# Splitting the first graph's adjacency-mask loads around its partition-wide maximum

A Trainium2 kernel in Tile, reviewed for correctness before it was run.

## The reference

~~~python
import numpy as np
import jax
import jax.numpy as jnp
def _softmax(x, axis=-1):
    return jax.nn.softmax(x, axis=axis)
def _gelu(x):
    return jax.nn.gelu(x, approximate=True)
def _silu(x):
    return jax.nn.silu(x)
def _sigmoid(x):
    return jax.nn.sigmoid(x)
def _layernorm(x, axis=-1, eps=1e-5):
    m = jnp.mean(x, axis=axis, keepdims=True)
    v = jnp.var(x, axis=axis, keepdims=True)
    return (x - m) / jnp.sqrt(v + eps)
def _scatter_add(tgt, idx, src, axis=0):
    return tgt.at[idx].add(src)
def _segment_sum(src, seg, n):
    return jax.ops.segment_sum(src, seg, n)
kernel_name = 'mk_adj_resnorm_d4_adj_128_ffbc93'
def setup_inputs(seed: int = 0):
    np.random.seed(seed)
    _w = jnp.asarray
    def _rec_inputs():
        import jax
        import jax.numpy as jnp
        _gk = jax.random.key(seed)
        x = -0.0005207 + 1.001 * jax.random.normal(jax.random.fold_in(_gk, 1), (16, 1024, 128), jnp.float32)
        _a = jax.random.bernoulli(jax.random.fold_in(_gk, 2), 0.03125, (16, 1024, 1024))
        adj = _a.astype(jnp.int32)
        return x, adj
    x, adj = _rec_inputs()
    def _L0_gnn_setup():
        import jax, jax.numpy as jnp
        import numpy as np
        NEG_INF = -1000000000.0
        LEAKY_ALPHA = 0.2
        key = jax.random.key(seed)
        k1, k2, k3, k4 = jax.random.split(key, 4)
        B, N, F, U = (8, 2048, 128, 128)
        X = jax.random.normal(k1, (B, N, F), dtype=jnp.float32)
        A = jax.random.randint(k2, (B, N, N), 0, 2, dtype=jnp.int32)
        W = jax.random.normal(k3, (F, U), dtype=jnp.float32) * 0.1
        a = jax.random.normal(k4, (2 * U, 1), dtype=jnp.float32) * 0.1
        return {'X': X, 'A': A, 'W': W, 'a': a}
    _L0_gnn_all = _L0_gnn_setup()
    _L0_gnn_in = {k: v for k, v in _L0_gnn_all.items() if k in ('W', 'a', )}
    del _L0_gnn_all
    def _L1_gnn_setup():
        import jax, jax.numpy as jnp
        import numpy as np
        B, N = (4, 2048)
        IN_F, OUT_F, H = (128, 128, 8)
        HD = OUT_F // H
        ALPHA = 0.2
        TIME_DECAY = 0.1
        key = jax.random.key(seed)
        k1, k2, k3, k4, k5 = jax.random.split(key, 5)
        node_features = jax.random.normal(k1, (B, N, IN_F), dtype=jnp.float32)
        adj_matrix = jax.random.randint(k2, (B, N, N), 0, 2, dtype=jnp.int32)
        time_matrix = jax.random.uniform(k3, (B, N, N), dtype=jnp.float32)
        def xavier(k, shape, fan_in, fan_out):
            bound = 1.414 * np.sqrt(6.0 / (fan_in + fan_out))
            return jax.random.uniform(k, shape, minval=-bound, maxval=bound, dtype=jnp.float32)
        W = xavier(k4, (H, IN_F, HD), IN_F, HD)
        a = xavier(k5, (H, 2 * HD, 1), 2 * HD, 1)
        return {'node_features': node_features, 'adj_matrix': adj_matrix, 'time_matrix': time_matrix, 'W': W, 'a': a}
    _L1_gnn_all = _L1_gnn_setup()
    _L1_gnn_in = {k: v for k, v in _L1_gnn_all.items() if k in ('W', 'a', )}
    del _L1_gnn_all
    def _L2_gnn_setup():
        import jax, jax.numpy as jnp
        import numpy as np
        NUM_RELATIONS = 8
        INPUT_DIM = 128
        HIDDEN_DIM = 128
        LN_EPS = 1e-05
        key = jax.random.key(seed)
        k0, k1, k2, k3, k4 = jax.random.split(key, 5)
        B, T = (4, 2048)
        node_features = jax.random.normal(k0, (B, T, INPUT_DIM), dtype=jnp.float32)
        spatial_matrix = jax.random.randint(k1, (B, T, T), 0, NUM_RELATIONS, dtype=jnp.int32)
        bound = float(np.sqrt(6.0 / (INPUT_DIM + HIDDEN_DIM)))
        rel_weights = jax.random.uniform(k2, (NUM_RELATIONS, INPUT_DIM, HIDDEN_DIM), jnp.float32, -bound, bound)
        lin_bound = float(1.0 / np.sqrt(INPUT_DIM))
        self_w = jax.random.uniform(k3, (HIDDEN_DIM, INPUT_DIM), jnp.float32, -lin_bound, lin_bound)
        self_b = jax.random.uniform(k4, (HIDDEN_DIM,), jnp.float32, -lin_bound, lin_bound)
        ln_gamma = jnp.ones((HIDDEN_DIM,), jnp.float32)
        ln_beta = jnp.zeros((HIDDEN_DIM,), jnp.float32)
        return {'node_features': node_features, 'spatial_matrix': spatial_matrix, 'rel_weights': rel_weights, 'self_w': self_w, 'self_b': self_b, 'ln_gamma': ln_gamma, 'ln_beta': ln_beta}
    _L2_gnn_all = _L2_gnn_setup()
    _L2_gnn_in = {k: v for k, v in _L2_gnn_all.items() if k in ('rel_weights', 'self_w', 'self_b', 'ln_gamma', 'ln_beta', )}
    del _L2_gnn_all
    def _L3_gnn_setup():
        import jax, jax.numpy as jnp
        import numpy as np
        NEG_INF = -9000000000000000.0
        key = jax.random.key(seed)
        k1, k2, k3 = jax.random.split(key, 3)
        B, S, F = (8, 2048, 128)
        H, D = (4, 32)
        features = jax.random.normal(k1, (B, S, F), dtype=jnp.float32)
        adj_matrix = jax.random.randint(k2, (B, S, S), 0, 2, dtype=jnp.int32)
        limit = float(np.sqrt(6.0 / (F + D)))
        W = jax.random.uniform(k3, (H, F, D), dtype=jnp.float32, minval=-limit, maxval=limit)
        return {'features': features, 'adj_matrix': adj_matrix, 'W': W}
    _L3_gnn_all = _L3_gnn_setup()
    _L3_gnn_in = {k: v for k, v in _L3_gnn_all.items() if k in ('W', )}
    del _L3_gnn_all
    return {
        "x": x,
        "adj": adj,
        "L0_gnn_W": _L0_gnn_in["W"],
        "L0_gnn_a": _L0_gnn_in["a"],
        "L1_gnn_W": _L1_gnn_in["W"],
        "L1_gnn_a": _L1_gnn_in["a"],
        "L2_gnn_rel_weights": _L2_gnn_in["rel_weights"],
        "L2_gnn_self_w": _L2_gnn_in["self_w"],
        "L2_gnn_self_b": _L2_gnn_in["self_b"],
        "L2_gnn_ln_gamma": _L2_gnn_in["ln_gamma"],
        "L2_gnn_ln_beta": _L2_gnn_in["ln_beta"],
        "L3_gnn_W": _L3_gnn_in["W"],
    }
def reference(x, adj, L0_gnn_W, L0_gnn_a, L1_gnn_W, L1_gnn_a, L2_gnn_rel_weights, L2_gnn_self_w, L2_gnn_self_b, L2_gnn_ln_gamma, L2_gnn_ln_beta, L3_gnn_W):
    import jax
    import jax.numpy as jnp
    def _L0_gnn_ref(X, A, W, a):
        import jax, jax.numpy as jnp
        import numpy as np
        NEG_INF = -1000000000.0
        LEAKY_ALPHA = 0.2
        H = jnp.einsum('bnf,fu->bnu', X, W)
        U = H.shape[-1]
        a_src = a[:U, 0]
        a_dst = a[U:, 0]
        s = H @ a_src
        t = H @ a_dst
        e = s[:, :, None] + t[:, None, :]
        e = jax.nn.leaky_relu(e, negative_slope=LEAKY_ALPHA)
        mask = jnp.where(A > 0, 0.0, NEG_INF).astype(e.dtype)
        attention = jax.nn.softmax(e + mask, axis=-1)
        H_out = jnp.einsum('bij,bju->biu', attention, H)
        return jax.nn.relu(H_out)
    def _L1_gnn_ref(node_features, adj_matrix, time_matrix, W, a):
        import jax, jax.numpy as jnp
        import numpy as np
        B, N = (4, 2048)
        IN_F, OUT_F, H = (128, 128, 8)
        HD = OUT_F // H
        ALPHA = 0.2
        TIME_DECAY = 0.1
        current_time = jnp.max(time_matrix)
        time_weights = jnp.exp(-TIME_DECAY * (current_time - time_matrix))
        h = jnp.einsum('bni,hio->bhno', node_features, W)
        a_src = a[:, :HD, 0]
        a_dst = a[:, HD:, 0]
        e_i = jnp.einsum('bhnd,hd->bhn', h, a_src)
        e_j = jnp.einsum('bhnd,hd->bhn', h, a_dst)
        e = e_i[:, :, :, None] + e_j[:, :, None, :]
        e = jax.nn.leaky_relu(e, negative_slope=ALPHA)
        e = e * time_weights[:, None, :, :]
        mask = adj_matrix[:, None, :, :] == 0
        e = jnp.where(mask, -jnp.inf, e)
        attention = jax.nn.softmax(e, axis=-1)
        out = jnp.einsum('bhij,bhjo->bhio', attention, h)
        out = jnp.transpose(out, (0, 2, 1, 3)).reshape(node_features.shape[0], node_features.shape[1], -1)
        return jax.nn.elu(out)
    def _L2_gnn_ref(node_features, spatial_matrix, rel_weights, self_w, self_b, ln_gamma, ln_beta):
        import jax, jax.numpy as jnp
        import numpy as np
        NUM_RELATIONS = 8
        INPUT_DIM = 128
        HIDDEN_DIM = 128
        LN_EPS = 1e-05
        num_relations = rel_weights.shape[0]
        dtype = node_features.dtype
        B, T, _ = node_features.shape
        agg = jnp.zeros((B, T, rel_weights.shape[2]), dtype=dtype)
        for r in range(1, num_relations):
            mask = (spatial_matrix == r).astype(dtype)
            degree = jnp.clip(mask.sum(axis=2, keepdims=True), 1e-06, None)
            neighbors = jnp.einsum('bts,bsd->btd', mask / degree, node_features)
            agg = agg + neighbors @ rel_weights[r]
        self_feat = node_features @ self_w.T + self_b
        out = agg + self_feat
        mean = out.mean(axis=-1, keepdims=True)
        var = out.var(axis=-1, keepdims=True)
        out = (out - mean) * jax.lax.rsqrt(var + LN_EPS) * ln_gamma + ln_beta
        return jax.nn.relu(out)
    def _L3_gnn_ref(features, adj_matrix, W):
        import jax, jax.numpy as jnp
        import numpy as np
        NEG_INF = -9000000000000000.0
        D = W.shape[-1]
        Wh = jnp.einsum('bsf,hfd->bhsd', features, W)
        scores = jnp.einsum('bhsd,bhtd->bhst', Wh, Wh) / jnp.sqrt(jnp.float32(D))
        scores = jnp.where(adj_matrix[:, None, :, :] > 0, scores, NEG_INF)
        attn = jax.nn.softmax(scores, axis=-1)
        h = jnp.einsum('bhst,bhtd->bhsd', attn, Wh)
        B, H, S, _ = h.shape
        return jnp.transpose(h, (0, 2, 1, 3)).reshape(B, S, H * D)
    x = _layernorm(x + _L0_gnn_ref(x, adj, L0_gnn_W, L0_gnn_a), axis=-1)
    x = _layernorm(x + _L1_gnn_ref(x, adj, adj, L1_gnn_W, L1_gnn_a), axis=-1)
    x = _layernorm(x + _L2_gnn_ref(x, adj, L2_gnn_rel_weights, L2_gnn_self_w, L2_gnn_self_b, L2_gnn_ln_gamma, L2_gnn_ln_beta), axis=-1)
    x = _layernorm(x + _L3_gnn_ref(x, adj, L3_gnn_W), axis=-1)
    return x
_drawn_inputs = setup_inputs
def setup_inputs(seed=0):
    import zlib
    import numpy as np
    out = dict(_drawn_inputs(seed))
    spreads = {'L2_gnn_ln_gamma': (1.0, 0.2), 'L2_gnn_ln_beta': (0.0, 0.1)}
    factors = {}
    for name, (base, spread) in spreads.items():
        noise = np.random.default_rng([zlib.crc32(name.encode()), seed]).standard_normal(out[name].shape)
        drawn = base * np.exp(spread * noise) if base else spread * noise
        out[name] = jnp.asarray(drawn.astype(out[name].dtype))
    for name, factor in factors.items():
        out[name] = (out[name] * factor).astype(out[name].dtype)
    return out
~~~

## The kernel before

This version read memory that it had not written, or went out of bounds:

~~~text
RuntimeError: Attempt to read data for sbuf tensor m_12_107 (id: 34) accessed memory that's uninitialized
~~~

Parts that the change does not touch are left out, as marked.

~~~python
import math
from contextlib import ExitStack
import concourse.bass as bass
import concourse.tile as tile
from concourse import bass_isa, mybir
from concourse._compat import with_exitstack
from concourse.masks import make_identity
F32 = mybir.dt.float32
BF16 = mybir.dt.bfloat16
I32 = mybir.dt.int32
AF = mybir.ActivationFunctionType
ALU = mybir.AluOpType
AX = mybir.AxisListType
PSUM = bass.MemoryType.PSUM
P = 128
HALF = 512
EPS = 1e-5
SLOPE = 0.2
DECAY = 0.1
EXP_ROOM = 60.0
FAR = 2.0**100
def natural(nodes):
# ... lines 23 to 46 left out
class Plan:
    LAG = 0.2
    SLACK = 0.00
    SWITCH = 0.1
    SAME = 38.6
    WINDOW = {"DVE": 0.35, "SP": 1.64, "POOL": 24.06, "PE": 0.06, "ACT": 0.57}
    URGENT = 87.32
    AHEAD = 4322.0
# ... lines 55 to 202 left out
):
    nc = tc.nc
    B, N, F = x.shape
    NB = N // P
    HB = NB // 2
# ... lines 208 to 213 left out
    SLOT = 2 * P
# ... lines 215 to 217 left out
    const = ctx.enter_context(tc.tile_pool(name="bconst", bufs=1))
    dram = ctx.enter_context(tc.tile_pool(name="bdram", bufs=1, space=bass.MemoryType.DRAM))
    psum = ctx.enter_context(tc.tile_pool(name="bpsum", bufs=1, space=PSUM))
    wks = [psum.tile([P, 2 * HALF], F32, name=f"wk{n}") for n in range(2)]
    acc1_both = psum.tile([P, 2 * HALF], F32, name="acc1")
    acc1s = [acc1_both[:, n * HALF : (n + 1) * HALF] for n in range(2)]
    acc3s = [psum.tile([P, HALF], F32, name=f"acc3_{n}") for n in range(2)]
    ident = const.tile([P, P], F32, name="b_ident")
    far = const.tile([P, P], BF16, name="far")
    eps = const.tile([P, 1], F32, name="b_eps")
    nc.gpsimd.memset(eps, EPS)
    ones = const.tile([P, D3], F32, name="ones")
    nc.vector.memset(ones, 1.0)
    neg_one = const.tile([P, 1], F32, name="neg_one")
    nc.gpsimd.memset(neg_one, -1.0)
    warm = const.tile([P, 1], F32, name="warm")
    nc.gpsimd.memset(warm, 0.0)
    squares = const.tile([P, B * NB * 2 - NB], F32, name="squares")
    degrees = const.tile([P, B * NB, 1], F32, name="degrees")
    LATER1 = 97.64
    LATER3 = -23.76
    LATERX = 326.39
    sbuf = ctx.enter_context(tc.tile_pool(name="bsbuf", bufs=1))
    plan = Plan()
    def places(pool, count, shape, dtype=F32):
        tiles = [sbuf.tile(shape, dtype, name=f"{pool}_{n}") for n in range(count)]
# ... lines 244 to 249 left out
    def constant(name, shape):
        plan.pool(name, [const.tile(shape, F32, name=name)])
# ... lines 252 to 262 left out
    plan.pool("square", [dram.tile([P, P], F32, name="square")])
# ... lines 264 to 284 left out
    for n in range(2):
        plan.pool(f"rows{n}", [dram.tile([(1, H1)[n], N], F32, name=f"rows{n}_{m}") for m in range(2)])
# ... lines 287 to 300 left out
        return t.rearrange("p (k c) -> p k c", c=P)
    def transposes(pt, parts):
        for k, part in enumerate(parts):
            nc.tensor.transpose(pt[:, k * P : (k + 1) * P], part, ident)
    def products(xT, w, due, into, us, floor=0.0):
        out = Buf("wk", "products")
        cols = w.cols
        def emit():
            for k in range(HB):
                nc.tensor.matmul(
                    out.t[:, k * SLOT : k * SLOT + cols],
                    lhsT=xT.t[:, k * P : (k + 1) * P],
                    rhs=w.t,
                    start=True,
                    stop=True,
                )
        step("PE", us, due - 34.04, emit, [xT, w], [out], holds=[into], floor=floor)
        return out, lambda: out.t.rearrange("p (k c) -> p k c", c=SLOT)[:, :, :cols]
    def turned(x_nat, chunk, due):
        pt, xT = Buf("wk", "pt"), Buf("xTc", "xTc")
        step(
            "PE", 0.44, due - 36.91, lambda: transposes(pt.t, [x_nat.t[:, chunk * HB + k, :] for k in range(HB)]),
            [(x_nat, chunk), xT, identity], [pt],
        )
        step("ACT", 0.47, due - 26.74, lambda: nc.scalar.copy(xT.t, pt.t[:, :HALF]), [pt], [xT])
        return xT
    def over_partitions(v, op, shape, due, op_us=None):
        got = little(f"all{shape[1]}", shape)
        step("POOL", 0.6 if op_us is None else op_us, due - 324.65, lambda: nc.gpsimd.partition_all_reduce(got.t, v.t, P, op), [v, heated], [got], lag=0.6)
        return got
    def sums(y, half, tot, due):
        ks = slice(half * HB, (half + 1) * HB)
        step(
            "DVE", 0.62, due + 121.26, lambda: nc.vector.tensor_reduce(tot.t[:, ks], y.t[:, ks, :], AX.X, ALU.add),
            [(y, half)], [(tot, half)],
        )
    def layernorm(y, tot, due, rest=None, half=None):
        off, squared, rstd, shift = (little(n, [P, NB]) for n in ("off", "squared", "rstd", "shift"))
        junk = little("junk", [P, P])
        ks = slice(0, NB) if half is None else slice(half * HB, (half + 1) * HB)
        pairs = range(ks.start // 2, ks.stop // 2)
        tot_of = (tot, half)
        def minus_mean():
            if rest:
                nc.vector.scalar_tensor_tensor(
                    off.t, in0=tot.t, scalar=-1.0 / F, in1=rest.t, op0=ALU.mult, op1=ALU.add
                )
            else:
                nc.vector.tensor_scalar(off.t[:, ks], tot.t[:, ks], -1.0 / F, None, ALU.mult)
        step("DVE", 0.1, due - 286.59, minus_mean, [tot_of, rest] if rest else [tot_of], [off])
        def square(pair):
            for k in (2 * pair, 2 * pair + 1):
                nc.scalar.activation(
                    junk.t, y.t[:, k, :], AF.Square, bias=off.t[:, k : k + 1], accum_out=squared.t[:, k : k + 1]
                )
        for pair in pairs:
            step(
                "ACT", 1.05, due + pair - 4.97, lambda pair=pair: square(pair), [off, (y, pair // 2)], [(squared, pair), junk]
            )
        due += 4
        about, var = little("about", [P, NB]), little("var", [P, NB])
        step(
            "ACT", 0.17, due - 218.79,
            lambda: nc.scalar.activation(about.t[:, ks], squared.t[:, ks], AF.Ln, bias=eps, scale=1.0 / F),
            [squared], [about],
        )
        step(
            "ACT", 0.17, due - 223.78,
            lambda: nc.scalar.activation(about.t[:, ks], about.t[:, ks], AF.Exp, scale=-0.5), [], [about],
        )
        step(
            "DVE", 0.1, due - 71.52,
            lambda: nc.vector.tensor_scalar(var.t[:, ks], squared.t[:, ks], -0.5 / F, -0.5 * EPS, ALU.mult, ALU.add),
            [squared], [var],
        )
        due += 3
        def newton():
            y0, y1 = about.t[:, ks], rstd.t[:, ks]
            nc.vector.tensor_tensor(y1, y0, y0, ALU.mult)
            nc.vector.tensor_tensor(y1, y1, var.t[:, ks], ALU.mult)
            nc.vector.scalar_tensor_tensor(y1, in0=y1, scalar=1.5, in1=y0, op0=ALU.add, op1=ALU.mult)
            nc.vector.tensor_tensor(shift.t[:, ks], off.t[:, ks], y1, ALU.mult)
        step("DVE", 0.35, due - 364.11, newton, [about, var, off], [rstd, shift])
        def apply(pair):
            for k in (2 * pair, 2 * pair + 1):
                nc.scalar.activation(
                    y.t[:, k, :], y.t[:, k, :], AF.Identity, bias=shift.t[:, k : k + 1], scale=rstd.t[:, k : k + 1]
                )
        for pair in pairs:
            step("ACT", 0.77, due + pair - 6.48, lambda pair=pair: apply(pair), [shift, rstd], [(y, pair // 2)])
    def rows_everywhere(r, flat, count, due):
        pt, rT = Buf("wk", "pt"), Buf("rT", "rT")
        kept = Buf(f"rows{int(count > 1)}", "rows")
        step(
            "PE", 0.2, due + 127.52, lambda: nc.tensor.transpose(pt.t[: count * NB, :P], flat(r.t), ident), [r, rT, identity], [pt]
        )
        step("ACT", 0.2, due - 468.48, lambda: nc.scalar.copy(rT.t[: count * NB, :], pt.t[: count * NB, :P]), [pt], [rT])
        step(
            "SP", 0.5, due - 648.91,
            lambda: nc.sync.dma_start(
                out=kept.t.rearrange("h (k p) -> (h k) p", p=P), in_=rT.t[: count * NB, :]
            ),
            [rT], [kept], lag=2.5,
        )
        return kept
    def load(due, into, out, in_, part=None):
        step("SP", 0.45, due - 100.67, lambda: nc.sync.dma_start(out=out(), in_=in_), [], [(into, part)], lag=3.0)
    def constants(due):
        none = Buf("z", "none")
        step("DVE", 0.2, due - 1000, lambda: nc.vector.memset(none.t[:, :P], 0.0), [], [none])
        for n, (out_, in_) in enumerate(
            (
                (lambda: square_of.t, lambda: none.t[:, :P]),
                (lambda: square_of.t.rearrange("p q -> (p q)")[:: P + 1].rearrange("(p c) -> p c", c=1), lambda: ones[:, :1]),
                (lambda: ident, lambda: square_of.t),
            )
        ):
            step(
                "ACT", 0.1, due - 1000,
                lambda out_=out_, in_=in_: nc.scalar.dma_start(out=out_(), in_=in_()),
                [none] if n == 0 else [square_of] if n == 2 else [], [square_of] if n < 2 else [identity], lag=2.5,
            )
            if n == 0:
                def table():
                    nc.scalar.preload_act_table_set("natural_log_exp_and_others")
                    nc.scalar.activation(warm, warm, AF.Exp)
                step("ACT", 1.5, due - 1000, table, [], [heated])
        step("DVE", 0.2, due - 102.58, lambda: nc.vector.tensor_scalar(far, ident, -FAR, None, ALU.mult), [identity], [farther])
        step(
            "POOL", 0.5, due - 1000, lambda: nc.gpsimd.partition_all_reduce(warm, warm, P, bass_isa.ReduceOp.add),
            [], [heated],
        )
    def weights(due):
        t = Buf("z", "prep")
        load(due - 1900, w0c, lambda: w0c.t[:, :P], w0, 0)
        load(due - 1800, t, lambda: t.t[:, : 2 * P], a0.rearrange("k o -> (k o)").partition_broadcast(P), 0)
        def joined0():
            w = w0c.t[:, :P].unsqueeze(1).to_broadcast([P, 2, P])
            a, aw = (t.t[:, n : n + 2 * P].rearrange("p (k u) -> p k u", k=2) for n in (0, 2 * P))
            nc.vector.tensor_tensor(aw, a, w, ALU.mult)
            nc.vector.tensor_reduce(w0c.t[:, P : P + 2], aw, AX.X, ALU.add)
            nc.vector.memset(w0c.t[:, P + 2 :], -1.0 / F)
        step("DVE", 0.9, due - 158.18, joined0, [(t, 0)], [w0c, (t, 1)])
        due += 90
        u = Buf("z", "prep")
        load(due - 80.68, w1c, lambda: w1c.t[:, :P].rearrange("p (h o) -> p h o", h=H1), w1.rearrange("h f o -> f h o"), 0)
        load(due + 328.55, u, lambda: u.t[:, : 2 * P], a1.rearrange("h k o -> (h k o)").partition_broadcast(P), 0)
        def joined1():
            a = u.t[:, : 2 * P].rearrange("p (h k d) -> p h k d", h=H1, k=2)
            aw = u.t[:, 2 * P : 4 * P].rearrange("p (k h d) -> p k h d", k=2, h=H1)
            for k in range(2):
                nc.vector.tensor_tensor(
                    aw[:, k], a[:, :, k, :], w1c.t[:, :P].rearrange("p (h o) -> p h o", h=H1), ALU.mult
                )
            nc.vector.tensor_reduce(w1c.t[:, P:], aw.rearrange("p k h d -> p (k h) d"), AX.X, ALU.add)
        step("DVE", 1.1, due - 15.01, joined1, [(u, 0)], [w1c, (u, 1)])
        due += 60
        load(due - 286.56, w2c, lambda: w2c.t[:, P:], w2[1], 0)
        load(due + 16.85, u, lambda: u.t[:, 4 * P : 5 * P], self_w, 2)
        load(due - 510.79, rows["self_b"], lambda: rows["self_b"].t, self_b.partition_broadcast(P))
        pt = Buf("wk", "pt")
        step("PE", 0.2, due + 261.42, lambda: transposes(pt.t, [u.t[:, 4 * P : 5 * P]]), [(u, 2), identity], [pt])
        step("ACT", 0.2, due + 294.55, lambda: nc.scalar.copy(w2c.t[:, :P], pt.t[:, :P]), [pt], [(w2c, 1)])
        load(due + 178.09, w3c, lambda: w3c.t.rearrange("p (h d) -> p h d", h=H3), w3.rearrange("h f d -> f h d"))
        for name, row in (("gamma", gamma), ("beta", beta)):
            load(due - 72.19, rows[name], lambda name=name: rows[name].t, row.partition_broadcast(P))
    def row_by_products(r, into, ks=range(NB)):
        def emit():
            for k in ks:
                nc.tensor.matmul(
                    into.t[:, k * P : (k + 1) * P], lhsT=r()[:, k : k + 1].to_broadcast([P, P]), rhs=ident,
                    start=True, stop=True,
                )
        return emit
    graphs = [{} for _ in range(B)]
    def before0(b, due):
        G = graphs[b]
        G["m"] = [Buf("m", f"m_{b}_{j}") for j in range(NB)]
        def masks(js, due, after):
            for j in js:
                m = G["m"][j]
                step(
                    "POOL", 0.55, due - 60 + 5 * j + 336.05,
                    lambda m=m, j=j: nc.gpsimd.dma_start(out=m.t, in_=adjT[b, j * P : (j + 1) * P, :]),
                    after, [m], lag=(5.0 + j if j < 4 else 1.6 + 1.05 * j) if b == 0 else 8.0 + 1.05 * j if b == 1 else 5.6,
                    floor=0.0 if b < 2 else 124 * b - 110 + 5 * j,
                )
        if b == 1:
            masks(range(NB), due + 40, [G["after"]])
        else:
            masks(range(3) if b == 0 else range(NB), due, [])
        x0 = G["x"] = Buf("x0", f"x0_{b}")
        hd = G["hd"] = Buf("hd", f"hd_{b}")
        mean = G["mean"] = little("mean", [P, NB, 1])
        for chunk in range(2):
            xT = Buf("xT0", "xT0")
            step(
                "SP", 0.45, due + 50.23 - 1000 * (b == 0),
                lambda xT=xT, chunk=chunk: nc.sync.dma_start(
                    out=xT.t, in_=xT_in[b, :, chunk * HALF : (chunk + 1) * HALF]
                ),
                [], [xT], lag=3.5,
            )
            ps, view = products(xT, w0c, due + 75.48, hd, 1.2, 0.0 if b < 2 else 118 * b - 130)
            step(
                "ACT", 0.5, due - 43.48,
                lambda view=view, chunk=chunk: nc.scalar.copy(
                    hd.t[:, chunk * HB : (chunk + 1) * HB, : P + 2], view()[:, :, : P + 2]
                ),
                [ps], [hd],
            )
            step(
                "ACT", 0.12, due - 340.95,
                lambda view=view, chunk=chunk: nc.scalar.copy(
                    mean.t[:, chunk * HB : (chunk + 1) * HB, :], view()[:, :, P + 2 :]
                ),
                [ps], [(mean, chunk)],
            )
        top = little("top0", [P, 1])
        due += 4
        step("DVE", 0.1, due - 113.37, lambda: nc.vector.tensor_reduce(top.t, hd.t[:, :, P + 1], AX.X, ALU.max), [hd], [top])
        most = over_partitions(top, bass_isa.ReduceOp.max, [P, 1], due + 45.24)
        if b == 0:
            masks(range(4, NB), due - 8, [most])
            for later in graphs[1:2]:
                later["after"] = most
        rel, r, q = little("rel0", [P, NB]), little("r0", [P, NB]), little("q0", [P, NB])
        G["q0"] = q
        due += 4
        step(
            "DVE", 0.15, due + 85.57,
            lambda: nc.vector.tensor_scalar(r.t, hd.t[:, :, P], most.t, 0.0, ALU.add, ALU.max), [hd, most], [r],
        )
        step(
            "DVE", 0.15, due - 408.04,
            lambda: nc.vector.tensor_scalar(rel.t, hd.t[:, :, P + 1], most.t, None, ALU.subtract), [hd, most], [rel],
        )
        step("ACT", 0.15, due + 12.68, lambda: nc.scalar.activation(r.t, r.t, AF.Exp, scale=-(1.0 - SLOPE)), [], [r])
        if b == 0:
            R0 = G["R0"] = Buf("wk", "R0_0")
            for half in range(2):
                step(
                    "PE", 1.0, due - 320.62 + half, row_by_products(lambda: r.t, R0, range(half * HB, half * HB + HB)), [r, identity], [(R0, half)]
                )
        else:
            kept = rows_everywhere(r, lambda t: t, 1, due - 505.36)
            R0 = G["R0"] = Buf("R", f"R0_{b}")
            step(
                "SP", 2.0, due - 140.69,
                lambda: nc.sync.dma_start(out=R0.t, in_=kept.t.rearrange("h n -> (h n)").partition_broadcast(P)),
                [kept], [R0], lag=2.0,
            )
        step("ACT", 0.15, due + 63.59, lambda: nc.scalar.activation(q.t, rel.t, AF.Exp, scale=1.0 - SLOPE), [rel], [q])
        step("ACT", 0.15, due + 45.51, lambda: nc.scalar.activation(hd.t[:, :, P], rel.t, AF.Exp, scale=SLOPE), [rel], [hd])
        due += 4
        def scaled(pair):
            for k in (2 * pair, 2 * pair + 1):
                nc.scalar.activation(hd.t[:, k, :P], hd.t[:, k, :P], AF.Copy, scale=hd.t[:, k, P : P + 1])
        for pair in range(4):
            step("ACT", 0.6, due + pair + 176.49, lambda pair=pair: scaled(pair), [], [(hd, pair)])
        step("SP", 2.0, due + 191.1, lambda: nc.sync.dma_start(out=x0.t, in_=natural(x[b])), [], [x0], lag=2.5)
    def layer0(b, due):
        G = graphs[b]
        hd, R0, q, m = G["hd"], G["R0"], G["q0"], G["m"]
        y = G["x1"] = Buf("x1", f"x1_{b}")
        tot = little("tot", [P, NB])
        for half in range(2):
            cols = slice(half * HALF, (half + 1) * HALF)
            av, made = [Buf("acc1", f"av0_{n}") for n in range(2)], []
            def weights(j, z, cols=cols):
                nc.vector.scalar_tensor_tensor(
                    z.t[:, (j % 2) * HALF : (j % 2 + 1) * HALF],
                    in0=R0.t[:, cols],
                    scalar=q.t[:, j : j + 1],
                    in1=m[j].t[:, cols],
                    op0=ALU.max,
                    op1=ALU.mult,
                )
            def weighted(j, z, av=av):
                for k in range(HB):
                    at = (j % 2) * HALF + k * P
                    nc.tensor.matmul(
                        av[k // 2].t.rearrange("p (k c) -> p k c", k=2)[:, k % 2, : P + 1],
                        lhsT=z.t[:, at : at + P],
                        rhs=hd.t[:, j, : P + 1],
                        start=j == 0 and k % 2 == 0,
                        stop=j == NB - 1 and k % 2 == 1,
                        skip_group_check=True,
                    )
            for j in range(NB):
                if j % 2 == 0:
                    z = Buf("z", f"z0_{half}_{j}")
                at = due + half * 10 + j
                made.append(step("DVE", 0.66, at + 241.57, lambda j=j, z=z, f=weights: f(j, z), [(R0, half), q, m[j]], [(z, j % 2)]))
                step("PE", 0.89, at + 48.41, lambda j=j, z=z, f=weighted: f(j, z), [(z, j % 2), (hd, j // 2)], av)
            plan.user("acc1", (25 if b == 1 else 129 * b) + half * 10, av, made)
            for n in range(2):
                rd = little("rd0", [P, 2, 1])
                def share(n=n, rd=rd, half=half, av=av):
                    for k in range(2):
                        nc.scalar.activation(
                            y.t[:, half * HB + 2 * n + k, :],
                            av[n].t.rearrange("p (k c) -> p k c", k=2)[:, k, :P],
                            AF.Relu,
                            scale=rd.t[:, k, :],
                            accum_out=tot.t[:, half * HB + 2 * n + k : half * HB + 2 * n + k + 1],
                        )
                at = due + half * 10 + 10
                step(
                    "DVE", 0.1, at + 1.19,
                    lambda n=n, rd=rd, av=av: nc.vector.reciprocal(
                        rd.t, av[n].t.rearrange("p (k c) -> p k c", k=2)[:, :, P : P + 1]
                    ),
                    [av[n]], [rd],
                )
                step("ACT", 0.68, at - 73.44, share, [av[n], rd], [(y, half), (tot, 2 * half + n)])
            ks = slice(half * HB, (half + 1) * HB)
            step(
                "DVE", 0.6, at - 79.39,
                lambda ks=ks: nc.vector.tensor_tensor(y.t[:, ks, :], y.t[:, ks, :], G["x"].t[:, ks, :], ALU.add),
                [G["x"]], [(y, half)],
            )
        layernorm(y, tot, due + 83.53, G["mean"])
    def before1(b, due):
        G = graphs[b]
        x1 = G["x1"]
        hh = G["hh1"] = Buf("hh1", f"hh1_{b}")
        e = little("e1", [P, NB, 2 * H1])
        def heads():
            return hh.t[:, :, : H1 * W1].rearrange("p k (h c) -> p k h c", c=W1)
        for chunk in range(2):
            ks = slice(chunk * HB, (chunk + 1) * HB)
            xT = turned(x1, chunk, due + chunk + 27.45)
            ps, view = products(xT, w1c, due + chunk + 38.6, hh, 1.08)
            step(
                "ACT", 0.15, due + chunk - 22.3,
                lambda ks=ks, view=view: nc.scalar.copy(e.t[:, ks, :], view()[:, :, P:]), [ps], [(e, chunk)],
            )
            step(
                "ACT", 0.5, due + chunk + 109.45,
                lambda ks=ks, view=view: nc.scalar.copy(
                    heads()[:, ks, :, :D1], view()[:, :, :P].rearrange("p k (h o) -> p k h o", h=H1)
                ),
                [ps], [(hh, chunk)],
            )
        due += 5
        top = little("top1", [P, H1])
        step(
            "DVE", 0.2, due - 4.92,
            lambda: nc.vector.tensor_reduce(
                top.t, e.t[:, :, H1:].rearrange("p k h -> p h k"), AX.X, ALU.max
            ),
            [e], [top],
        )
        most = over_partitions(top, bass_isa.ReduceOp.max, [P, H1], due - 70.97)
        rel, q, r = little("rel1", [P, NB, H1]), little("q1", [P, NB, H1]), little("r1", [P, H1, NB])
        G["q1"] = q
        due += 3
        def rows():
            nc.vector.tensor_tensor(
                r.t,
                e.t[:, :, :H1].rearrange("p k h -> p h k"),
                most.t.unsqueeze(2).to_broadcast([P, H1, NB]),
                ALU.add,
            )
            nc.vector.tensor_scalar(r.t, r.t, 0.0, None, ALU.max)
        step("DVE", 0.4, due + 21.99, rows, [e, most], [r])
        step("ACT", 0.2, due + 95.99, lambda: nc.scalar.activation(r.t, r.t, AF.Exp, scale=-(1.0 - SLOPE)), [], [r])
        kept = rows_everywhere(r, lambda t: t.rearrange("p h k -> p (h k)"), H1, due - 92.15)
        G["R"] = [Buf("R", f"R_{b}_{h}") for h in range(H1)]
        for h, R in enumerate(G["R"]):
            if b == 0 and h < G1:
                pt = Buf("wk", "pt")
                step("PE", 1.9, due + h + 356.06, row_by_products(lambda h=h: r.t[:, h, :], pt), [r, identity], [pt])
                step("ACT", 1.0, due + h + 205.6, lambda R=R, pt=pt: nc.scalar.copy(R.t, pt.t), [pt], [R])
                continue
            step(
                "SP", 1.7, due + 60 * (h // G1) + h + 131.27,
                lambda h=h, R=R: nc.sync.dma_start(out=R.t, in_=kept.t[h, :].partition_broadcast(P)),
                [kept], [R], lag=2.0, floor=75.0 if b == 0 else 0.0,
            )
# ... lines 682 to 702 left out
    def layer1(b, due, span):
        G = graphs[b]
# ... lines 705 to 771 left out
    def last1(b, due):
        G = graphs[b]
# ... lines 774 to 791 left out
    def layer2(b, due):
        G = graphs[b]
# ... lines 794 to 897 left out
    def before3(b, due):
        G = graphs[b]
# ... lines 900 to 952 left out
    def layer3(b, due, span):
        G = graphs[b]
# ... lines 955 to 1126 left out
    PERIOD = 132.08
# ... lines 1128 to 1142 left out
    both = const.tile([P, 2], F32, name="b_both")
    nc.vector.tensor_reduce(both[:, 0:1], squares, AX.X, ALU.add)
    nc.vector.tensor_reduce(both[:, 1:2], degrees.rearrange("p n c -> p (n c)"), AX.X, ALU.add)
    more = const.tile([P, 1], F32, name="b_more")
# ... lines 1147 to 1167 left out
):
    nc = tc.nc
    B, N, F = x.shape
    NB = N // P
    HB = NB // 2
    H1, _, D1 = w1.shape
    H3, _, D3 = w3.shape
    R = w2.shape[0]
# ... lines 1176 to 1179 left out
    const = ctx.enter_context(tc.tile_pool(name="const", bufs=1))
    dram = ctx.enter_context(tc.tile_pool(name="dram", bufs=1, space=bass.MemoryType.DRAM))
    wk_pool = ctx.enter_context(tc.tile_pool(name="wk", bufs=2, space=PSUM))
    acc1_pool = ctx.enter_context(tc.tile_pool(name="acc1", bufs=2, space=PSUM))
    acc_pool = ctx.enter_context(tc.tile_pool(name="acc", bufs=2, space=PSUM))
    def psum2(name):
        return wk_pool.tile([P, 2 * HALF], F32, tag="wk", name=name)
    def psum1(pool, name):
        return pool.tile([P, HALF], F32, tag="acc", name=name)
    ident = const.tile([P, P], F32, name="ident")
    make_identity(nc, ident)
    neg_half = const.tile([P, NB], F32, name="neg_half")
    nc.gpsimd.memset(neg_half, -0.5)
    w0_sb = const.tile([P, P], F32, name="w0_sb")
    nc.sync.dma_start(out=w0_sb, in_=w0)
    w1_sb = const.tile([P, H1, D1], F32, name="w1_sb")
    nc.sync.dma_start(out=w1_sb, in_=w1.rearrange("h f o -> f h o"))
    w2_sb = const.tile([P, R - 1, P], F32, name="w2_sb")
    nc.sync.dma_start(out=w2_sb, in_=w2[1:R].rearrange("r f d -> f r d"))
    w3_sb = const.tile([P, H3, D3], F32, name="w3_sb")
    nc.sync.dma_start(out=w3_sb, in_=w3.rearrange("h f d -> f h d"))
    rows = {}
    for name, row in (("b", self_b), ("gamma", gamma), ("beta", beta)):
        rows[name] = const.tile([P, P], F32, name=f"{name}_bc")
        nc.sync.dma_start(out=rows[name], in_=row.partition_broadcast(P))
    self_wT = const.tile([P, P], F32, name="self_wT")
    wa0 = const.tile([P, 2], F32, name="wa0")
    wa1 = const.tile([P, 2 * H1], F32, name="wa1")
    with tc.tile_pool(name="prep", bufs=1) as prep:
        sw = prep.tile([P, P], F32, name="sw")
# ... lines 1210 to 1213 left out
        a0_bc = prep.tile([P, 2, P], F32, name="a0_bc")
# ... lines 1215 to 1218 left out
        t0 = prep.tile([P, 2, P], F32, name="t0")
        nc.vector.tensor_tensor(t0, a0_bc, w0_sb.unsqueeze(1).to_broadcast([P, 2, P]), ALU.mult)
        nc.vector.tensor_reduce(wa0, t0, AX.X, ALU.add)
        a1_bc = prep.tile([P, H1, 2, D1], F32, name="a1_bc")
# ... lines 1223 to 1226 left out
        t1 = prep.tile([P, 2, H1, D1], F32, name="t1")
# ... lines 1228 to 1230 left out
    wa0_bc = const.tile([P, P], F32, name="wa0_bc")
    nc.vector.tensor_copy(wa0_bc, wa0[:, 0:1].to_broadcast([P, P]))
    wa1_bc = const.tile([P, H1, P], F32, name="wa1_bc")
    nc.vector.tensor_copy(wa1_bc, wa1[:, :H1].unsqueeze(2).to_broadcast([P, H1, P]))
    largest = const.tile([P, B * NB], F32, name="largest")
    cmax = const.tile([P, 1], F32, name="cmax")
    def blocks(t):
        return t.rearrange("p (k c) -> p k c", k=NB)
    def transposed(pool, x_nat, name, **where):
# ... lines 1240 to 1242 left out
        xT = pool.tile([P, N], F32, **({"tag": "xT"} | where), name=f"xT_{name}")
# ... lines 1244 to 1252 left out
    def few_columns(pool, xT, w, cols, tag):
# ... lines 1254 to 1262 left out
        got = pool.tile([P, NB, cols], F32, tag=f"few{cols}", name=f"few_{tag}")
# ... lines 1264 to 1271 left out
    def over_partitions(pool, v, op, tag):
        got = pool.tile(list(v.shape), F32, tag=f"all{v.shape[1]}", name=f"all_{tag}")
        nc.gpsimd.partition_all_reduce(got, v, P, op)
        return got
    def layernorm(pool, small, y, tag, out_tag="nat"):
        stats = small.tile([P, NB, 6], F32, tag="stats", name=f"stats_{tag}")
        mv = small.tile([P, NB, 2], F32, tag="mv", name=f"mv_{tag}")
# ... lines 1279 to 1281 left out
        rstd = small.tile([P, NB], F32, tag="rstd", name=f"rstd_{tag}")
        nc.vector.tensor_scalar(rstd, mv[:, :, 1], EPS, None, ALU.add)
        nc.gpsimd.tensor_tensor(rstd, rstd, neg_half, ALU.pow)
        got = pool.tile([P, NB, P], F32, tag=out_tag, name=f"ln_{tag}")
# ... lines 1286 to 1291 left out
    with (
        tc.tile_pool(name="adj0", bufs=2 * NB) as adj_pool,
        tc.tile_pool(name="p0", bufs=2) as p_pool,
        tc.tile_pool(name="sb0", bufs=2) as sb,
        tc.tile_pool(name="sm0", bufs=2) as small,
    ):
        def layer0(b):
            xb = sb.tile([P, NB, P], F32, tag="x", name=f"x_{b}")
            nc.sync.dma_start(out=xb, in_=natural(x[b]))
            adj = []
            for j in range(NB):
                a = adj_pool.tile([P, N], I32, tag="adj", name=f"adj0_{b}_{j}")
# ... lines 1304 to 1307 left out
            tmax = small.tile([P, 1], F32, tag="tmax", name=f"tmax_{b}")
            nc.vector.tensor_reduce(tmax, t, AX.X, ALU.max)
            tmax = over_partitions(small, tmax, bass_isa.ReduceOp.max, f"t0_{b}")
            rel = small.tile([P, NB], F32, tag="rel", name=f"rel_{b}")
            nc.vector.tensor_scalar(rel, t, tmax, None, ALU.subtract)
            q = small.tile([P, NB], F32, tag="q", name=f"q_{b}")
            nc.scalar.activation(q, rel, AF.Exp, scale=1.0 - SLOPE)
            d = small.tile([P, NB], F32, tag="d", name=f"d_{b}")
            nc.scalar.activation(d, rel, AF.Exp, scale=SLOPE)
            s = spread(wa0_bc, xT, f"s0_{b}")
            r = sb.tile([P, N], F32, tag="r", name=f"r_{b}")
# ... lines 1319 to 1321 left out
            hd = sb.tile([P, NB, P + 1], F32, tag="hd", name=f"hd_{b}")
# ... lines 1323 to 1326 left out
            p = p_pool.tile([P, NB, N], F32, tag="p", name=f"p0_{b}")
# ... lines 1328 to 1334 left out
            y = sb.tile([P, NB, P], F32, tag="y", name=f"y0_{b}")
            for k0 in range(0, NB, 2):
# ... lines 1337 to 1347 left out
                rd = small.tile([P, 2, 1], F32, tag="rd0", name=f"rd0_{b}_{k0}")
# ... lines 1349 to 1354 left out
            kept = dram.tile([N, F], F32, name=f"x1_{b}")
# ... lines 1356 to 1359 left out
        top = small.tile([P, 1], F32, tag="top", name="top")
        nc.vector.tensor_reduce(top, largest, AX.X, ALU.max)
        nc.gpsimd.partition_all_reduce(cmax, top, P, bass_isa.ReduceOp.max)
    adj_pool = ctx.enter_context(tc.tile_pool(name="adj", bufs=8))
    sb = ctx.enter_context(tc.tile_pool(name="sb", bufs=2))
    nat1 = ctx.enter_context(tc.tile_pool(name="nat1", bufs=3))
    nat = ctx.enter_context(tc.tile_pool(name="nat", bufs=4))
    zp = ctx.enter_context(tc.tile_pool(name="z", bufs=5))
    small = ctx.enter_context(tc.tile_pool(name="sm", bufs=2))
    def lowered(bound, tag):
        low = small.tile([P, 1], F32, tag=f"low{tag[0]}", name=f"low_{tag}")
# ... lines 1371 to 1373 left out
    def back(av, tag):
        pt = psum2(f"pb_{tag}")
        for g, ps in enumerate(av):
            oT = sb.tile([P, HALF], F32, tag="oT", name=f"oT_{tag}_{g}")
# ... lines 1378 to 1382 left out
    def layer1(b, got):
        x1 = nat1.tile([P, NB, P], F32, tag="nat", name=f"x1in_{b}")
# ... lines 1385 to 1387 left out
        top = small.tile([P, 2 * H1], F32, tag="top1", name=f"top1_{b}")
        nc.vector.tensor_reduce(top, e.rearrange("p k c -> p c k"), AX.X, ALU.max)
        top = over_partitions(small, top, bass_isa.ReduceOp.max, f"e1_{b}")
        both = small.tile([P, H1], F32, tag="both", name=f"both_{b}")
        nc.vector.tensor_tensor(both, top[:, :H1], top[:, H1:], ALU.add)
        bound = small.tile([P, 1], F32, tag="bound1", name=f"bound1_{b}")
# ... lines 1394 to 1396 left out
        hh = sb.tile([P, NB, H1, 2 * D1], F32, tag="hh", name=f"hh1_{b}")
        nc.vector.tensor_copy(hh[:, :, :, :D1], h.rearrange("p k (h o) -> p k h o", h=H1))
        nc.gpsimd.memset(hh[:, :, :, D1:], 1.0)
        kind = sb.tile([P, NB, N], BF16, tag="kind", name=f"kind_{b}")
        o = nat1.tile([P, NB, H1, D1], F32, tag="nat", name=f"o1_{b}")
        for half in range(2):
            cols = slice(half * HALF, (half + 1) * HALF)
            e_i = []
            for g in range(2):
                eg = sb.tile([P, G1, HALF], F32, tag="ei", bufs=3, name=f"ei_{b}_{half}_{g}")
# ... lines 1407 to 1430 left out
            for j in range(NB):
                a = adj_pool.tile([P, HALF], I32, tag="adj", name=f"adj_{b}_{half}_{j}")
                nc.sync.dma_start(out=a, in_=adjT[b, j * P : (j + 1) * P, cols])
                nc.scalar.copy(kind[:, j, cols], a)
                tw = sb.tile([P, HALF], F32, tag="tw", name=f"tw_{b}_{half}_{j}")
                nc.vector.tensor_scalar(tw, a, cmax, DECAY, ALU.subtract, ALU.mult)
                nc.scalar.activation(tw, tw, AF.Exp)
                for g in range(2):
                    z = zp.tile([P, G1, HALF], F32, tag="z", name=f"z1_{b}_{half}_{j}_{g}")
# ... lines 1440 to 1467 left out
            rd = small.tile([P, 2 * HB, G1, 1], F32, tag="rd1", name=f"rd1_{b}_{half}")
# ... lines 1469 to 1478 left out
        m = nat1.tile([P, NB, P], F32, tag="nat", name=f"m1_{b}")
# ... lines 1480 to 1485 left out
    def layer2(b, x2, kind, got):
        xT = transposed(sb, x2, f"2_{b}")
        total = nat.tile([P, NB, P], F32, tag="nat", name=f"total_{b}")
# ... lines 1489 to 1491 left out
        def values(r):
            ps = project(xT, w2_sb[:, r - 1, :], f"y2_{b}_{r}")
            y = sb.tile([P, NB, 3 * P + 2], BF16, tag="y2", name=f"y2_{b}_{r}")
            hi, mid, lo = y[:, :, :P], y[:, :, P + 2 : 2 * P + 2], y[:, :, 2 * P + 2 :]
            rest = nat.tile([P, NB, P], F32, tag="nat", name=f"rest_{b}_{r}")
# ... lines 1497 to 1502 left out
        def of_relation(r, half):
            mask = zp.tile([P, NB, HALF], BF16, tag="z", name=f"mask_{b}_{r}_{half}")
# ... lines 1505 to 1508 left out
        def add_means(r, half, parts, mask):
            for k0 in range(0, HB, 2):
# ... lines 1511 to 1523 left out
                rd = small.tile([P, 2, 1], F32, tag="rd2", name=f"rd2_{b}_{r}_{half}_{k0}")
# ... lines 1525 to 1547 left out
    def layer3(b, x3, kind):
# ... lines 1549 to 1551 left out
        hh = sb.tile([P, NB, H3, 2 * D3], F32, tag="hh", name=f"hh3_{b}")
        nc.vector.tensor_copy(hh[:, :, :, :D3], wh)
        nc.gpsimd.memset(hh[:, :, :, D3:], 1.0)
        sq = nat.tile([P, NB, H3, D3], F32, tag="nat", name=f"sq_{b}")
        nc.gpsimd.tensor_tensor(sq, hh[:, :, :, :D3], hh[:, :, :, :D3], ALU.mult)
        norms = small.tile([P, NB * H3], F32, tag="norms", name=f"norms_{b}")
        nc.vector.tensor_reduce(norms, sq.rearrange("p k h d -> p (k h) d"), AX.X, ALU.add)
        bound = small.tile([P, 1], F32, tag="bound3", name=f"bound3_{b}")
# ... lines 1560 to 1563 left out
        whT = sb.tile([P, N], F32, tag="whT", bufs=1, name=f"whT_{b}")
        nc.scalar.copy(whT, spread(w, xT, f"whT_{b}"))
        o = nat.tile([P, NB, H3, D3], F32, tag="nat", name=f"o3_{b}")
        for half in range(2):
# ... lines 1568 to 1580 left out
            for j in range(NB):
                z = zp.tile([P, H3, HALF], F32, tag="z", name=f"z3_{b}_{half}_{j}")
# ... lines 1583 to 1610 left out
            rd = small.tile([P, 2 * HB, 2, 1], F32, tag="rd3", name=f"rd3_{b}_{half}")
# ... lines 1612 to 1636 left out
def tile_adj_resnorm(ctx: ExitStack, tc: tile.TileContext, x, adjT, *weights_and_out, xT):
    nc = tc.nc
    verdict = ctx.enter_context(tc.tile_pool(name="verdict", bufs=1))
    wrong = verdict.tile([P, 1], I32, name="wrong")
# ... lines 1641 to 1644 left out
_INS = [
# ... lines 1646 to 1658 left out
def kernel(**inputs):
# ... lines 1660 to 1664 left out
    def given(name, a):
        a = np.ascontiguousarray(a)
        arrays[f"in_{name}_dram"] = a
        return nc.dram_tensor(f"in_{name}_dram", a.shape, mybir.dt.from_np(a.dtype), kind="ExternalInput").ap()
# ... lines 1669 to 1673 left out
    args.append(nc.dram_tensor("out_dram", x.shape, F32, kind="ExternalOutput").ap())
# ... lines 1675 to 1679 left out
~~~

## The change

The kernel plans its steps per engine and streams sixteen graphs through four graph layers. For the first graph, the adjacency blocks go to the Pool queue in two groups: an early group with no prerequisite, and the rest after the cross-partition maximum `most`, so that the maximum is not stuck behind every load. The change sets the early group to four of the eight blocks, and the second group takes blocks four to seven. Later graphs still load all eight blocks in one group.

~~~diff
--- before.py
+++ after.py
@@ -487,9 +487,9 @@
                 )
         if b == 1:
             masks(range(NB), due + 40, [G["after"]])
         else:
-            masks(range(3) if b == 0 else range(NB), due, [])
+            masks(range(4) if b == 0 else range(NB), due, [])
         x0 = G["x"] = Buf("x0", f"x0_{b}")
         hd = G["hd"] = Buf("hd", f"hd_{b}")
         mean = G["mean"] = little("mean", [P, NB, 1])
         for chunk in range(2):
~~~

## The check

The check is the build for the chip, then a run in the instruction-level simulator with its race detector on. The run must end, and the outputs must be finite and agree with the reference within bounds. The ways it can end:

A. it passes
B. a data race: two accesses to the same memory (SBUF, PSUM or DRAM) that nothing orders, a PSUM bank conflict among them
C. a semaphore race: a wait that different increments can meet, or an increment or clear that is not ordered with a wait and can change what the wait sees
D. deadlock or hang: instructions wait on each other for ever, whether the build finds the cycle, the simulator stops, or the run times out
E. NaN or inf turns up in an output or on the way
F. wrong values: finite, but they differ from the reference by more than the check allows
G. a read of memory that was never written or still holds another tile's data, or an access out of bounds
H. the build refuses the kernel: no space, an operand or instruction that the hardware rules do not allow, or a check of the builder such as low-precision accumulation
I. the chip stops the program with an error

## The review, before the run

**Coverage of the masks.** With `N = 1024`, `NB = 8`. `G["m"]` holds eight buffers, and `layer0` reads `m[j]` for every `j in range(NB)`, in both halves.
- Before the change, graph 0 issued `range(3)` and then `masks(range(4, NB), due - 8, [most])`. That is seven loads, and block 3 had no writer.
- The reported read of `m_12_107` fits a mask buffer given a slot only at its first read, in memory never written.
- Now the loads are 0–3 and 4–7. That makes eight loads, each index once, with no overlap.
- The lag model `5.0 + j if j < 4` breaks at the same place, so four is the split the rest of the code expects.
- Graph 1 uses `range(NB)` behind `G["after"]`, and graphs 2–15 use `range(NB)` with no prerequisite. All are complete.

**Contents of each load.** `out=m.t, in_=adjT[b, j * P : (j + 1) * P, :]` fills a full [128, 1024] tile. The lambda binds `m=m, j=j`, so there is no late capture. The int32 adjacency goes out on `nc.gpsimd`, the queue a casting DMA needs according to the Trainium skill's DMA page.

**Ordering of the masks.** The load lists `[m]` as written and the weight step lists `m[j]` as read, so the plan must emit the load first. Tile then adds the semaphore from the tile accesses. Block 3 previously had no such edge and now has one.

**Slots.** Eight masks for each of two graphs may be live at once. The pool's count is not shown. Demand does not rise, because the unwritten buffer already took a slot (`m_12`) when it was read. It now takes one at its load, somewhat earlier.

**Deadlock on Pool.** The early four loads need nothing. The late four need `most`, which needs `top`, then `hd`, then the first products and `heated`. None of these reads a mask. Graph 1's masks wait on the same `most`, so there is no cycle. One more DMA ahead of the reduce delays it but cannot block it.

**PSUM in layer 0.** Each `av` bank holds two column groups. `start=j == 0 and k % 2 == 0` clears the bank once. The second group finds its bits clear and overwrites, which is the idiom on the skill's PSUM page. Block 0 is still loaded first by due time. The `start` flag depends on `j == 0` being emitted first; the shared `av` writes keep that order, and the change does not touch it.

**R0 for graph 0.** It sits in a `wk` slot (two banks) throughout layer 0, which leaves one `wk` slot for transposes and products. That is tight but unchanged.

**Uninitialised reads elsewhere.**
- `turned` writes 512 columns and copies 512.
- `products` writes `cols` per slot and the view stops at `cols`.
- `rows_everywhere` copies only `count * NB` partitions.
- `layernorm` with a half uses `ks` consistently.

**Numerics.** `max(R0, q) * m` with `hd` scaled by `exp(0.2*rel)` reproduces the leaky-ReLU softmax up to a row factor, and column `P` supplies the denominator. With the `s + most` clamp, both factors are at most 1. The Newton step is `y0*(1.5 - 0.5*(var+eps)*y0²)`, which is correct. Rows average 32 neighbours, so an empty row is very unlikely.

**Least trusted.** The earlier run stopped in the first graph, so later stages never had a chance to show a fault. Several of those are not shown: the bodies of `layer1` to `layer3`, the `Plan` allocator, and whether every one of the 248 columns of `squares` is written before the final reduce. The extra step also shifts the planned order, which could expose a missing plan dependency. Nothing in the visible code shows such a gap, and the build already accepted the old program.

Chances: A 0.77, B 0.03, C 0.01, D 0.05, E 0.02, F 0.05, G 0.04, H 0.02, I 0.01.

Forecast: A.

## The result

The version passed the check.

## Why

**The mask loads decide the case.** `layer0` reads `m[j].t[:, cols]` for every `j in range(NB)`, and `NB` is 1024 / 128 = 8. In graph 0 the earlier version loaded `range(3)` and `range(4, NB)`, so blocks 0, 1, 2 and 4 to 7 had a writer and block 3 had none. The earlier run ended on a read of uninitialised `m_12_107`. With `range(4)` the two groups cover 0 to 7 once each. The two versions differ only in this bound, one failed and the other passed, so the pair of runs settles the cause.

That `m_12_107` held graph 0's block 3 is an inference. The message names a tensor and no graph, but no other mask block in the shown code lacks a load.

**Load against use.** The load step writes `[m]` and the weight step lists `[(R0, half), q, m[j]]` as reads. The plan can therefore place the load first, and Tile puts the wait between the DMA and the Vector instruction because both touch the same tile. Before the change, block 3 had a reader and no producer to be ordered against.

**The second group and the maximum.** The late loads and graph 1's loads carry `most` as a prerequisite. `most` comes from `top`, `hd`, the first products and `heated`, and none of these reads a mask. The prerequisites shown form no cycle. One further early load adds no prerequisite to the reduction; it may delay it on the Pool queue, depending on how `Plan` orders the two.

**Accumulation in layer 0.** Each `av` bank takes two groups of 129 columns, 256 columns apart. `start=j == 0 and k % 2 == 0` clears the bank's bits once, and the second group's first matmul finds clear bits and overwrites. A `start` on both groups would clear the first group's bits; its next matmul would overwrite the partial sum and give wrong finite values (not run).

**PSUM space.** Two `wk` tiles of two banks, `acc1` with two and two `acc3` tiles with one each make eight banks, all of PSUM. The change adds no tile.

**Range of the weights.** `rel` is at most 0, so `q` is at most 1. `r` is clamped at 0 before `scale=-(1.0 - SLOPE)`, so `R0` is at most 1. Where the clamp acts, every score in the row is negative and `max(R0, q)` is 1, which is the correct weight up to the row's own factor.

**Nearby slips.**
- `range(5)` would load block 4 twice with the same bytes. That costs time; whether `Plan` handles a second load into the same buffer is not shown (not run).
- A later graph missing one block could find an older graph's mask in a reused plan buffer. Those bytes are written, so the likely result is wrong values rather than an uninitialised read (not run).

**Not settled.** The bodies of `layer1` to `layer3`, the allocator in `Plan` and the size of the `m` pool are not printed; the name `m_12` suggests at least thirteen tiles. The code also has a second set of layer functions and a `wrong` tile. The pass does not say which path supplied the output. It covers one run, and says nothing of speed.

## On a chip

The Trainium skill's page "ScalarE: Activation LUTs" describes table cubics generated to a per-function error budget, and measures `exp` off by up to 165 ULP. How the plan's `lag` and `due` figures fare against real DMA times is open, and nothing shown measures it.

## The review in hindsight

The forecast was right. The deciding step was the count of indices: 0 to 2 and 4 to 7 before, 0 to 3 and 4 to 7 after, set against a reader that walks `range(NB)`. The review backed it with `5.0 + j if j < 4` in the lag expression, which breaks at the same block.

Some statements were firmer than the shown text allows.
- "The earlier run stopped in the first graph" is an inference; the error names a tensor and no graph.
- "Demand does not rise" counts buffers but not how long they live. Block 3 now holds its slot from its load onward, so peak demand could have risen, and the pool's size is not printed.
- "Block 0 is still loaded first by due time" and "the shared `av` writes keep that order" rest on how `Plan` ranks steps, and that body is left out.

None of them changed the outcome.

## What to carry to other kernels

When a loop over blocks is split into groups with different prerequisites, write out the index sets and compare their union with the set the reader walks. A gap leaves a reader with no producer, and no ordering by dependencies can supply one. Look for other constants that encode the same split, such as a timing model with its own boundary: a disagreement between them shows before any run.
